# Schedule positions of the last quarter's layernorm, transposes, gating and ranking among the shared-FFN blocks of a GNN and mixture-of-experts kernel

A Trainium2 kernel in raw Bass, reviewed for correctness before it was run.

## The reference

~~~python
import numpy as np
import jax
import jax.numpy as jnp
def _softmax(x, axis=-1):
    return jax.nn.softmax(x, axis=axis)
def _gelu(x):
    return jax.nn.gelu(x, approximate=True)
def _silu(x):
    return jax.nn.silu(x)
def _sigmoid(x):
    return jax.nn.sigmoid(x)
def _layernorm(x, axis=-1, eps=1e-05):
    m = jnp.mean(x, axis=axis, keepdims=True)
    v = jnp.var(x, axis=axis, keepdims=True)
    return (x - m) / jnp.sqrt(v + eps)
def _scatter_add(tgt, idx, src, axis=0):
    return tgt.at[idx].add(src)
def _segment_sum(src, seg, n):
    return jax.ops.segment_sum(src, seg, n)
kernel_name = 'mk_adj_ffn_d1_adj_r2_495cfe'
def setup_inputs(seed: int=0):
    np.random.seed(seed)
    _w = jnp.asarray
    def _rec_inputs():
        import jax
        import jax.numpy as jnp
        _gk = jax.random.key(seed)
        x = 4.136e-05 + 0.9999 * jax.random.normal(jax.random.fold_in(_gk, 1), (2048, 256), jnp.float32)
        _a = jax.random.bernoulli(jax.random.fold_in(_gk, 2), 0.00195312, (2048, 2048))
        _a = jnp.logical_or(_a, jnp.swapaxes(_a, -1, -2))
        _af = _a.astype(jnp.float32)
        adj = _af
        return (x, adj)
    x, adj = _rec_inputs()
    def _L0_gnn_setup():
        import jax, jax.numpy as jnp
        import numpy as np
        N = 8192
        D_IN = 256
        D_OUT = 256
        AVG_DEG = 32.0
        key = jax.random.key(seed)
        k1, k2, k3, k4 = jax.random.split(key, 4)
        p = AVG_DEG / N
        adjacency = (jax.random.uniform(k1, (N, N)) < p).astype(jnp.float32)
        adjacency = jnp.maximum(adjacency, adjacency.T)
        node_degree = jnp.sum(adjacency, axis=1, keepdims=True) + 1.0
        x = jax.random.normal(k2, (N, D_IN), dtype=jnp.float32)
        W = jax.random.normal(k3, (D_IN, D_OUT), dtype=jnp.float32) * (1.0 / np.sqrt(D_IN))
        b = jax.random.normal(k4, (D_OUT,), dtype=jnp.float32) * 0.01
        return {'x': x, 'adjacency': adjacency, 'node_degree': node_degree, 'W': W, 'b': b}
    _L0_gnn_all = _L0_gnn_setup()
    _L0_gnn_in = {k: v for k, v in _L0_gnn_all.items() if k in ('W', 'b')}
    del _L0_gnn_all
    def _L0_ffn_setup():
        import jax, jax.numpy as jnp
        import numpy as np
        E = 8
        K = 1
        D = 256
        I = 1024
        B, T = (2, 1024)
        key = jax.random.key(seed)
        ks = jax.random.split(key, 7)
        s = 0.02
        x = jax.random.normal(ks[0], (B, T, D), jnp.float32)
        gate_w = jax.random.normal(ks[1], (E, D), jnp.float32) * s
        w1 = jax.random.normal(ks[2], (E, I, D), jnp.float32) * s
        w2 = jax.random.normal(ks[3], (E, D, I), jnp.float32) * s
        w3 = jax.random.normal(ks[4], (E, I, D), jnp.float32) * s
        sw1 = jax.random.normal(ks[5], (I, D), jnp.float32) * s
        sw2 = jax.random.normal(ks[6], (D, I), jnp.float32) * s
        return {'x': x, 'gate_w': gate_w, 'w1': w1, 'w2': w2, 'w3': w3, 'sw1': sw1, 'sw2': sw2}
    _L0_ffn_all = _L0_ffn_setup()
    _L0_ffn_in = {k: v for k, v in _L0_ffn_all.items() if k in ('gate_w', 'w1', 'w2', 'w3', 'sw1', 'sw2')}
    del _L0_ffn_all
    return {'x': x, 'adj': adj, 'L0_gnn_W': _L0_gnn_in['W'], 'L0_gnn_b': _L0_gnn_in['b'], 'L0_ffn_gate_w': _L0_ffn_in['gate_w'], 'L0_ffn_w1': _L0_ffn_in['w1'], 'L0_ffn_w2': _L0_ffn_in['w2'], 'L0_ffn_w3': _L0_ffn_in['w3'], 'L0_ffn_sw1': _L0_ffn_in['sw1'], 'L0_ffn_sw2': _L0_ffn_in['sw2']}
def reference(x, adj, L0_gnn_W, L0_gnn_b, L0_ffn_gate_w, L0_ffn_w1, L0_ffn_w2, L0_ffn_w3, L0_ffn_sw1, L0_ffn_sw2):
    import jax
    import jax.numpy as jnp
    def _L0_gnn_ref(x, adjacency, node_degree, W, b):
        import jax, jax.numpy as jnp
        import numpy as np
        N = 8192
        D_IN = 256
        D_OUT = 256
        AVG_DEG = 32.0
        n = adjacency.shape[0]
        a_hat = adjacency + jnp.eye(n, dtype=adjacency.dtype)
        dinv = jax.lax.rsqrt(node_degree)
        a_norm = dinv * a_hat * dinv
        pooled = a_norm @ x + x
        return jax.nn.relu(pooled @ W + b)
    def _L0_ffn_ref(x, gate_w, w1, w2, w3, sw1, sw2):
        import jax, jax.numpy as jnp
        import numpy as np
        E = 8
        K = 1
        D = 256
        I = 1024
        B, T = (2, 1024)
        xf = x.reshape(-1, D)
        logits = xf @ gate_w.T
        wts, idx = jax.lax.top_k(logits, K)
        wts = jax.nn.softmax(wts, axis=-1)
        comb = jnp.einsum('nke,nk->ne', jax.nn.one_hot(idx, E, dtype=xf.dtype), wts)
        h = jax.nn.silu(jnp.einsum('nd,eid->nei', xf, w1)) * jnp.einsum('nd,eid->nei', xf, w3)
        y = jnp.einsum('nei,edi->nd', h * comb[:, :, None], w2)
        y = y + jax.nn.gelu(xf @ sw1.T, approximate=False) @ sw2.T
        return y.reshape(x.shape)
    deg = jnp.maximum((adj != 0).astype(jnp.float32).sum(-1), 1.0)
    x = x + _L0_gnn_ref(_layernorm(x, axis=-1), adj, deg[..., None], L0_gnn_W, L0_gnn_b)
    x = x + _L0_ffn_ref(_layernorm(x, axis=-1)[None], L0_ffn_gate_w, L0_ffn_w1, L0_ffn_w2, L0_ffn_w3, L0_ffn_sw1, L0_ffn_sw2)[0]
    return x
_drawn_inputs = setup_inputs
def setup_inputs(seed=0):
    import zlib
    import numpy as np
    out = dict(_drawn_inputs(seed))
    spreads = {}
    factors = {'L0_gnn_b': 8.0}
    for name, (base, spread) in spreads.items():
        noise = np.random.default_rng([zlib.crc32(name.encode()), seed]).standard_normal(out[name].shape)
        drawn = base * np.exp(spread * noise) if base else spread * noise
        out[name] = jnp.asarray(drawn.astype(out[name].dtype))
    for name, factor in factors.items():
        out[name] = (out[name] * factor).astype(out[name].dtype)
    return out
~~~

## The kernel before

This version passed the check below.

Parts that the change does not touch are left out, as marked.

~~~python
from contextlib import ExitStack
import concourse.bass as bass
from concourse import mybir
F32 = mybir.dt.float32
F32R = mybir.dt.float32r
BF16 = mybir.dt.bfloat16
I32 = mybir.dt.int32
U32 = mybir.dt.uint32
ALU = mybir.AluOpType
ACT = mybir.ActivationFunctionType
AX_X = mybir.AxisListType.X
P = 128
BANK = 512
EPS = 1e-5
def gnn_moe(nc, x_in, adj_t, w_in, b_in, gate_t, experts, sw1_t, sw2_t, out):
    N, D = x_in.shape
    E = gate_t.shape[1]
    I = sw1_t.shape[1]
    NT = N // P
    KD = D // P
    NI = I // P
    QT = BANK // P
    NQ = NT // QT
    CJ = 2
    NC = NT // CJ
    RAW = 4
    TURN = NT - 4
    AR = 4
    HALF = 2 * P
    NB = 2 * NQ * NI
    STEPS = NT + E - 1
    WCOL = experts.shape[2]
    W2AT = 2 * KD * I
    EC = 12
    ECW = WCOL // EC
    ER = 4
    EP = [0, W2AT // 4, W2AT, WCOL]
    EUP = W2AT // ECW
    IH = I // BANK
    assert KD == 2 and IH == 2 and NT == NQ * QT and RAW % 2 == 0 and NC % RAW == 0
    ROW = D + 2
    sorted_x = nc.dram_tensor("sorted_x", (STEPS * P, ROW), F32, kind="Internal").ap()
    base = (nc.sbuf_base + 31) // 32 * 32
    top = [base]
    size = {F32: 4, F32R: 4, BF16: 2, I32: 4, U32: 4}
    def place(name, shape, dtype, at=None):
        n = size[dtype]
        for k in shape[1:]:
            n *= k
        n = (n + 31) // 32 * 32
        where = top if at is None else at
        t = nc.alloc_sbuf_tensor_at(name, shape, dtype, offset=where[0])
        where[0] += n
        assert where[0] <= nc.sbuf_usable_end, (name, where[0])
        return t
    resid = place("resid", [P, NT, D], F32)
    y_at = [top[0]]
    rows = place("rows", [P, NT, ROW], F32)
    norm = rows[:, :, 0:D]
    xfT_hi = place("xfT_hi", [P, 2, KD, BANK], F32R)
    xfT_lo = place("xfT_lo", [P, 2, KD, BANK], F32R)
    y_rows = place("y_rows", [P, STEPS, D], F32, y_at)
    assert y_at[0] <= top[0]
    gel = place("gel", [P, 2, HALF], F32)
    gel_hi = place("gel_hi", [P, 2, HALF], F32R)
    gel_lo = place("gel_lo", [P, 2, HALF], F32R)
    xs = place("xs", [P, 2, D], F32)
    xsT_hi = place("xsT_hi", [P, KD, P], F32R)
    xsT_lo = place("xsT_lo", [P, KD, P], F32R)
    ident = place("ident", [P, P], F32)
    ident_r = place("ident_r", [P, P], F32R)
    ones = place("ones", [P, P], BF16)
    before = place("before", [P, P], BF16)
    gate_r = place("gate_r", [P, KD, HALF], F32R)
    gate_raw = place("gate_raw", [P, KD, E], F32)
    e_less = place("e_less", [P, NT, E], F32)
    k128 = place("k128", [P, E, NT], F32)
    s_iota = place("s_iota", [P, STEPS, E], F32)
    upto = place("upto", [P, E, E], F32)
    eps = place("eps", [P, 1], F32)
    stats = place("stats", [P, QT, 6], F32)
    mv = place("mv", [P, QT, 2], F32)
    rstd = place("rstd", [P, QT], F32)
    std = place("std", [P, QT], F32)
    deg = place("deg", [P, QT], F32)
    dinv2 = place("dinv2", [P, QT], F32)
    logit = place("logit", [P, NT, E], F32)
    top1 = place("top1", [P, NT], F32)
    choice = place("choice", [P, NT], F32)
    hot = place("hot", [P, NT, E], F32)
    hot_b = place("hot_b", [P, NT, E], BF16)
    rank = place("rank", [P, NT, E], F32)
    r_a = place("r_a", [P, NT, E], F32)
    scan = place("scan", [P, 2, NT // 2 + NT, E], F32)
    tiles = place("tiles", [P, E], F32)
    ends = place("ends", [P, E], F32)
    ebase = place("ebase", [P, E], F32)
    r_e = place("r_e", [P, E, NT], F32)
    r_s = place("r_s", [P, STEPS, E], F32)
    pos_f = place("pos_f", [P, NT], F32)
    pos = place("pos", [P, NT], U32)
    step_f = place("step_f", [P, STEPS], F32)
    step_chunks = place("step_chunks", [P, STEPS], I32)
    step_i = place("step_i", [P, STEPS], I32)
    step_slot = place("step_slot", [P, STEPS], I32)
    end_i = place("end_i", [P, E], I32)
    table_use = place("table_use", [P, 1], F32)
    wt_e = place("wt_e", [P, STEPS], F32)
    wt_r = place("wt_r", [P, STEPS], F32)
    meta = place("meta", [P, STEPS, 2], F32)
    row_wt = place("row_wt", [P, STEPS], F32)
    row_token = place("row_token", [P, STEPS], U32)
    sw_at = [top[0]]
    sw1_hi = place("sw1_hi", [P, KD, I], F32R)
    sw1_lo = place("sw1_lo", [P, KD, I], F32R)
    sw2_r = place("sw2_r", [P, NI, 2, D], F32R)
    sil = place("sil", [P, I], F32, sw_at)
    hid = place("hid", [P, I], F32, sw_at)
    hidT_hi = place("hidT_hi", [P, NI, P], F32R, sw_at)
    hidT_lo = place("hidT_lo", [P, NI, P], F32R, sw_at)
    assert sw_at[0] <= top[0]
    zero_at = [top[0]]
    eraw = place("eraw", [P, ER, ECW], F32)
    zeros = place("zeros", [P, ROW], F32, zero_at)
    front = [top[0]]
    ering = place("ering", [P, 2, 2, WCOL], F32R)
    zz = place("zz", [P, NT, 2, D], F32R, front)
    araw = place("araw", [P, RAW, CJ, BANK], F32, front)
    a_hi = place("a_hi", [P, AR, BANK], F32R, front)
    a_lo = place("a_lo", [P, AR, BANK], F32R, front)
    sw1_raw = place("sw1_raw", [P, KD, I], F32, front)
    sw2_raw = place("sw2_raw", [P, NI, D], F32, front)
    w_raw = place("w_raw", [P, KD, D], F32, front)
    w_hi = place("w_hi", [P, KD, D], F32R, front)
    w_lo = place("w_lo", [P, KD, D], F32R, front)
    bias = place("bias", [P, D], F32, front)
    agg_at = [front[0]]
    xnT_hi = place("xnT_hi", [P, 2, KD, P], F32R, front)
    xnT_lo = place("xnT_lo", [P, 2, KD, P], F32R, front)
    agg = place("agg", [P, QT, D], F32, agg_at)
    count = place("count", [P, 2, CJ, BANK], BF16, front)
    assert front[0] <= top[0], (front[0], top[0])
    LAST = (NQ - 2) * 2 * NI
    STD_AT, XF_AT, GATE_AT, RANKS_AT = 6, 10, 12, 14
    DVE_AT = 20
    with ExitStack() as ctx:
        bank = [ctx.enter_context(nc.psum_tensor(f"bank{i}", [P, BANK], F32)) for i in range(8)]
        def xf_bank(q, b):
            return bank[(0 if q == NQ - 1 else 4) + b]
        def logit_bank(q, b):
            return bank[(0 if q == NQ - 1 else 6) + b]
        def shared_bank(hq, k):
            return bank[(6 if hq % 2 else 2) + k]
        def sem(name):
            return ctx.enter_context(nc.semaphore(name))
        x_loaded = [sem(f"x_loaded{g}") for g in range(NQ)]
        bias_loaded = sem("bias_loaded")
        w_loaded = sem("w_loaded")
        shared_loaded = sem("shared_loaded")
        gate_loaded = sem("gate_loaded")
        adj_loaded = [sem(f"adj_loaded{r}") for r in range(RAW)]
        pad_zeroed = sem("pad_zeroed")
        consts = sem("consts")
        pool_self = sem("pool_self")
        dve_consts = sem("dve_consts")
        split_hi = sem("split_hi")
        split_lo = sem("split_lo")
        dve_self = sem("dve_self")
        var_ready = sem("var_ready")
        std_ready = sem("std_ready")
        ln_ready = sem("ln_ready")
        xnT_ps = sem("xnT_ps")
        xnT_hi_ok = sem("xnT_hi_ok")
        xnT_lo_ok = sem("xnT_lo_ok")
        z_ps = sem("z_ps")
        z_hi_ok = sem("z_hi_ok")
        z_ok = sem("z_ok")
        z_copied = sem("z_copied")
        bias_added = sem("bias_added")
        adj_hi_ok = sem("adj_hi_ok")
        adj_lo_ok = sem("adj_lo_ok")
        adj_counted = sem("adj_counted")
        agg_tile = sem("agg_tile")
        agg_sum = sem("agg_sum")
        deg_ps = sem("deg_ps")
        dinv_ok = sem("dinv_ok")
        agg_copied = sem("agg_copied")
        agg_free = sem("agg_free")
        xfT_ps = sem("xfT_ps")
        xfT_hi_ok = sem("xfT_hi_ok")
        xfT_lo_ok = sem("xfT_lo_ok")
        logit_ps = sem("logit_ps")
        logit_ok = sem("logit_ok")
        sh_ps = sem("sh_ps")
        sh_gelu = sem("sh_gelu")
        sh_hi = sem("sh_hi")
        sh_lo = sem("sh_lo")
        sh_used = sem("sh_used")
        sh_free = sem("sh_free")
        hot_ok = sem("hot_ok")
        rank_ps = sem("rank_ps")
        routed = sem("routed")
        top1_ok = sem("top1_ok")
        exp_ok = sem("exp_ok")
        scattered = sem("scattered")
        ehi_first = [sem(f"ehi_first{h}") for h in range(3)]
        ehi_loaded = [sem(f"ehi_loaded{h}") for h in range(3)]
        eraw_loaded = [sem(f"eraw_loaded{s}") for s in range(ER)]
        elo_ok = sem("elo_ok")
        xs_loaded = [sem(f"xs_loaded{s}") for s in range(2)]
        xsT_ps = sem("xsT_ps")
        xsT_hi_ok = sem("xsT_hi_ok")
        xsT_lo_ok = sem("xsT_lo_ok")
        up_ps = sem("up_ps")
        silu_ok = sem("silu_ok")
        hid_ok = sem("hid_ok")
        hidT_ps = sem("hidT_ps")
        hidT_hi_ok = sem("hidT_hi_ok")
        hidT_lo_ok = sem("hidT_lo_ok")
        steps_done = sem("steps_done")
        y_copied = sem("y_copied")
        y_ok = sem("y_ok")
        meta_loaded = sem("meta_loaded")
        token_ok = sem("token_ok")
        x2_stored = sem("x2_stored")
        out_stored = sem("out_stored")
        def acc(it):
            return bank[it]
        def two_tiles(xfT, q, b):
            return xfT[:, q % 2, :, b * HALF:(b + 1) * HALF].rearrange("p k (t n) -> p t k n", t=2)
        block = ctx.enter_context(nc.Block())
        @block.sync
        def _(sp):
            def rows_of_x(g):
                sp.dma_start(resid[:, g * QT:(g + 1) * QT, :],
                             x_in[g * QT * P:(g + 1) * QT * P, :].rearrange("(t p) d -> p t d", p=P)
                             ).then_inc(x_loaded[g], 16)
            def chunk(q, c, n):
                if n is not None:
                    sp.wait_ge(adj_lo_ok, (n - RAW + 1) * CJ)
                    sp.wait_ge(adj_counted, (n - RAW + 1) * CJ)
                src = adj_t[c * CJ * P:(c + 1) * CJ * P, bass.ds(q * BANK, BANK)]
                sp.dma_start(araw[:, c % RAW, :, :], src.rearrange("(j p) i -> p j i", p=P)
                             ).then_inc(adj_loaded[c % RAW], 16)
            rows_of_x(0)
            for c in range(NC):
                if c + 1 < NQ:
                    rows_of_x(c + 1)
                chunk(0, c, c if c >= RAW else None)
            with sp.Fori(1, NQ) as q:
                for c in range(NC):
                    chunk(q, c, q * NC + c)
            sp.wait_ge(pad_zeroed, 16)
            for e in range(E):
                for c in range(EC):
                    n = e * EC + c
                    if n >= ER:
                        sp.wait_ge(elo_ok, n - ER + 1)
                    sp.dma_start(eraw[:, c % ER, :], experts[e, :, c * ECW:(c + 1) * ECW]
                                 ).then_inc(eraw_loaded[c % ER], 16)
        @block.gpsimd
        def _(pool):
            selfs = [0]
            def then_wait(ins):
                selfs[0] += 1
                ins.then_inc(pool_self, 1)
                pool.wait_ge(pool_self, selfs[0])
            then_wait(pool.memset(ident[:], 0.0))
            pool.affine_select(out=ident[:], in_=ident[:], compare_op=ALU.not_equal, fill=1.0, base=0,
                               pattern=[[-1, P]], channel_multiplier=1).then_inc(consts, 1)
            then_wait(pool.memset(zeros[:], 0.0))
            pool.memset(zeros[:, D:D + 1], float(2 * NT * P)).then_inc(consts, 1)
            pool.iota(rows[:, :, D:D + 1], pattern=[[P, NT], [0, 1]], base=0, channel_multiplier=1,
                      allow_small_or_imprecise_dtypes=True).then_inc(consts, 1)
            then_wait(pool.memset(ones[:], 1.0))
            pool.affine_select(out=before[:], in_=ones[:], compare_op=ALU.is_gt, fill=0.0, base=0,
                               pattern=[[1, P]], channel_multiplier=-1).then_inc(consts, 1)
            then_wait(pool.memset(upto[:], 1.0))
            pool.affine_select(out=upto[:], in_=upto[:], compare_op=ALU.is_ge, fill=0.0, base=0,
                               pattern=[[1, E], [-1, E]], channel_multiplier=0).then_inc(consts, 1)
            pool.iota(e_less[:], pattern=[[0, NT], [1, E]], base=-E, channel_multiplier=0,
                      allow_small_or_imprecise_dtypes=True).then_inc(consts, 1)
            pool.iota(k128[:], pattern=[[0, E], [P, NT]], base=0, channel_multiplier=0,
                      allow_small_or_imprecise_dtypes=True).then_inc(consts, 1)
            pool.iota(s_iota[:], pattern=[[1, STEPS], [0, E]], base=0, channel_multiplier=0,
                      allow_small_or_imprecise_dtypes=True).then_inc(consts, 1)
            def adj_lows(q, first, last):
                for j in range(first, last):
                    adj_low(j % (RAW * CJ), q * NT + j)
            def adj_low(u, n):
                pool.wait_ge(adj_hi_ok, n + 1)
                pool.tensor_tensor(a_lo[:, u % AR, :], araw[:, u // CJ, u % CJ, :],
                                   a_hi[:, u % AR, :].bitcast(F32), ALU.subtract).then_inc(adj_lo_ok, 1)
            def first_lows():
                pool.wait_ge(bias_loaded, 16)
                for t in range(NT):
                    adj_low(t % (RAW * CJ), t)
                    pool.wait_ge(z_copied, t + 1)
                    pool.tensor_tensor(norm[:, t, :], norm[:, t, :], bias[:], ALU.add).then_inc(bias_added, 1)
            def shared_lows(first, n):
                if n == 0:
                    return
                def one(u, m):
                    pool.wait_ge(sh_hi, m + 1)
                    pool.tensor_tensor(gel_lo[:, u, :], gel[:, u, :], gel_hi[:, u, :].bitcast(F32),
                                       ALU.subtract).then_inc(sh_lo, 1)
                if n == 2:
                    for u in range(2):
                        one(u, first + u)
                else:
                    with pool.Fori(0, n // 2) as m:
                        for u in range(2):
                            one(u, m * 2 + (first + u))
            def expert_high(e, slot, h, loaded=ehi_loaded):
                src = experts[bass.ds(e, 1), :, :].rearrange("a p n -> (a p) n")
                pool.dma_start(ering[:, slot, 0, EP[h]:EP[h + 1]], src[:, EP[h]:EP[h + 1]]
                               ).then_inc(loaded[h], 16)
            def expert(e, slot, last=None):
                if last is not None:
                    pool.wait_ge(xsT_ps, last)
                    expert_high(e, slot, 0)
                    expert_high(e, slot, 1)
                for c in range(EC):
                    if c * ECW == EP[2] // 2 and last is not None:
                        pool.wait_ge(steps_done, last)
                        expert_high(e, slot, 2)
                    if c * ECW in EP:
                        pool.wait_ge(ehi_loaded[EP.index(c * ECW)], e * 16)
                    pool.wait_ge(eraw_loaded[c % ER], (e * (EC // ER) + (c // ER + 1)) * 16)
                    pool.tensor_tensor(ering[:, slot, 1, c * ECW:(c + 1) * ECW], eraw[:, c % ER, :],
                                       ering[:, slot, 0, c * ECW:(c + 1) * ECW].bitcast(F32),
                                       ALU.subtract).then_inc(elo_ok, 1)
            first_lows()
            adj_lows(1, 0, AR)
            for q in range(1, NQ):
                adj_lows(q, AR, NT)
                if q < NQ - 1:
                    shared_lows((q - 1) * 2 * NI, NI)
                    for j in range(AR):
                        adj_lows(q + 1, j, j + 1)
                        shared_lows((q - 1) * 2 * NI + NI + j * NI // AR, NI // AR)
            shared_lows(LAST, 2)
            pool.wait_ge(agg_free, NT)
            for h in range(3):
                expert_high(0, 0, h, ehi_first)
                shared_lows(LAST + 2 + 2 * h, 2)
            shared_lows(LAST + 8, XF_AT - 6)
            pool.wait_ge(ln_ready, 2 * NT)
            for h in range(3):
                expert_high(1, 1, h)
                shared_lows(LAST + XF_AT + 2 + 2 * h, 2)
            shared_lows(LAST + XF_AT + 8, DVE_AT - XF_AT - 8)
            pool.wait_ge(pad_zeroed, 16)
            pool.wait_ge(routed, 2)
# ... lines 355 to 373 left out
        def _(act):
# ... lines 375 to 405 left out
            LATER = (6, 9)
# ... lines 407 to 461 left out
            for q in range(1, NQ):
# ... lines 463 to 476 left out
                if q < NQ - 1:
                    shared_blocks((q - 1) * 2 * NI, NI)
                    for j in range(AR):
                        adj_highs(q + 1, j, j + 1)
                        shared_blocks((q - 1) * 2 * NI + NI + j * NI // AR, NI // AR)
            shared_blocks(LAST, STD_AT)
            stds(2 * NQ - 1)
            shared_blocks(LAST + STD_AT, XF_AT - STD_AT)
            xfT_highs(NQ - 1)
            shared_blocks(LAST + XF_AT, 4 * NI - XF_AT)
            def load_rows(s, u, dep):
                if dep is not None:
# ... lines 489 to 537 left out
        def _(dve):
# ... lines 539 to 708 left out
            ZT = NT // 2
# ... lines 710 to 802 left out
        def _(pe):
# ... lines 804 to 947 left out
            for q in range(1, NQ):
# ... lines 949 to 952 left out
                if q < NQ - 1:
                    shared((q - 1) * 2 * NI, 2 * NI, {1: degrees_read(q)})
            shared(LAST, 4 * NI, {1: degrees_read(NQ - 1), XF_AT: lambda: xf_transposes(NQ - 1), GATE_AT: lambda: gate(NQ - 1),
                                  RANKS_AT: ranks})
            def rows_transpose(u, loads):
                pe.wait_ge(xs_loaded[u], loads * 16)
# ... lines 959 to 1025 left out
def kernel(x, adj, L0_gnn_W, L0_gnn_b, L0_ffn_gate_w, L0_ffn_w1, L0_ffn_w2, L0_ffn_w3, L0_ffn_sw1, L0_ffn_sw2):
# ... lines 1027 to 1047 left out
    args = [nc.dram_tensor(k, v.shape, mybir.dt.from_np(v.dtype), kind="ExternalInput").ap()
            for k, v in arrays.items()]
    out = nc.dram_tensor("out", np.asarray(x).shape, F32, kind="ExternalOutput").ap()
# ... lines 1051 to 1054 left out
~~~

## The change

The last quarter's layernorm, its transposes, the gate logits and the rank computation are slotted between the remaining shared-FFN blocks so that their latency hides behind matmul work. The change moves these slots one or two blocks earlier: the standard deviation from block 6 to 4, the transposes from 10 to 9, the gate from 12 to 11 and the ranks from 14 to 13. Routing should finish sooner, so the expert phase can begin earlier. No arithmetic, buffer or semaphore is added.

~~~diff
--- before.py
+++ after.py
@@ -140,9 +140,9 @@
     agg = place("agg", [P, QT, D], F32, agg_at)
     count = place("count", [P, 2, CJ, BANK], BF16, front)
     assert front[0] <= top[0], (front[0], top[0])
     LAST = (NQ - 2) * 2 * NI
-    STD_AT, XF_AT, GATE_AT, RANKS_AT = 6, 10, 12, 14
+    STD_AT, XF_AT, GATE_AT, RANKS_AT = 4, 9, 11, 13
     DVE_AT = 20
     with ExitStack() as ctx:
         bank = [ctx.enter_context(nc.psum_tensor(f"bank{i}", [P, BANK], F32)) for i in range(8)]
         def xf_bank(q, b):
~~~

## The check

The check is the build for the chip, then a run in the instruction-level simulator with its race detector on. The run must end, and the outputs must be finite and agree with the reference within bounds. The ways it can end:

A. it passes
B. a data race: two accesses to the same memory (SBUF, PSUM or DRAM) that nothing orders, a PSUM bank conflict among them
C. a semaphore race: a wait that different increments can meet, or an increment or clear that is not ordered with a wait and can change what the wait sees
D. deadlock or hang: instructions wait on each other for ever, whether the build finds the cycle, the simulator stops, or the run times out
E. NaN or inf turns up in an output or on the way
F. wrong values: finite, but they differ from the reference by more than the check allows
G. a read of memory that was never written or still holds another tile's data, or an access out of bounds
H. the build refuses the kernel: no space, an operand or instruction that the hardware rules do not allow, or a check of the builder such as low-precision accumulation
I. the chip stops the program with an error

## The review, before the run

**Sizes.** `NT` = 16, `NQ` = 4, `NI` = 8, so `LAST = (NQ - 2) * 2 * NI` = 32. The final stretch is blocks 32 to 63. `DVE_AT` stays 20, so the Pool engine should supply `gel_lo` for blocks 32 to 51. The Vector engine, by its name, takes over at 52.

**Who uses the constants.** `XF_AT` is not only a hook on the PE. It also sets trip counts in Pool (`shared_lows(LAST + 8, XF_AT - 6)` and `shared_lows(LAST + XF_AT + 8, DVE_AT - XF_AT - 8)`). It sets trip counts in Activation too (`shared_blocks(LAST + STD_AT, XF_AT - STD_AT)` and `shared_blocks(LAST + XF_AT, 4 * NI - XF_AT)`).

**Least trusted place: `shared_lows` with an odd count.** Apart from n = 0 and n = 2, it runs `with pool.Fori(0, n // 2) as m` over pairs. An odd n such as 3 loses its last block, and no assert guards it.

- Before, `XF_AT` = 10: the counts are 2, then 3×2, then 4, then 3×2, then 2. That is 20 blocks, all even.
- After, `XF_AT` = 9: `XF_AT - 6` = 3, so `Fori(0, 1)` does labels 40 and 41 and drops 42. The three pairs are labelled 43 to 48. `DVE_AT - XF_AT - 8` = 3, so labels 49 and 50 run and 51 is dropped.
- Pool therefore issues 2+6+2+6+2 = 18 subtractions, not 20. If all 32 earlier ones happened, `sh_lo` ends Pool's part at 50 where 52 is due.

**Do the shifted labels corrupt data first?** Label 43 runs with u = 0, so it uses slot 0, which holds block 42. It waits for `sh_hi` >= 44, one block more than needed. Slot order is still alternating, so each subtraction works on the next block in turn, only under a stricter wait. Here the stricter wait cannot open a race by itself. It either passes, if the PE runs one up-projection ahead, or stalls already at this point.

**What happens at the shortage.** The PE's down-projection of block 50 needs the 51st low part. Pool has gone on to `pool.wait_ge(pad_zeroed, 16)` and `pool.wait_ge(routed, 2)` and issues no more shared lows. The Vector engine's first low, for block 52, needs slot 0 of `gel` to be refilled. With two slots, that refill must wait until block 50 has its low part. So PE and Activation wait on Pool's missing increment, and Vector on PE. Nothing breaks the circle.

**Activation.** Its counts become 4, 5 and 23. If the hidden `shared_blocks` is paired like `shared_lows`, it loses two more blocks and stalls at least as soon. If it handles odd counts, the Pool shortage alone is enough.

**Checked and found harmless:**

- PE hooks: odd keys already occur (`{1: degrees_read(q)}`), so 9, 11 and 13 are plausible positions.
- `pool.wait_ge(ln_ready, 2 * NT)` now comes after blocks 32 to 41. The PE reaches its hook at index 9 without needing more from Pool, so this wait is not itself the circle.
- `ering` slot 1 over the front region is still behind `ln_ready`; slot 0 is still behind `agg_free`.
- PSUM banks: `xf_bank` and `logit_bank` for the last quarter remain banks 0 and 1, and the shared banks remain 2, 3, 6 and 7. The move changes no bank.
- Order std < transposes < gate < ranks is kept.
- SBUF placement, dtypes and arithmetic are unchanged, and `Fori(0, 1)` is a legal loop.

**Remaining doubt.** Hidden Activation, Vector or PE code could choose a bank or slot by label rather than by parity. A race could then be reported before the stall. A hidden parity assert would refuse the build.

Chances: A 3%, B 4%, C 2%, D 86%, E 0.5%, F 2%, G 1%, H 1%, I 0.5%.

Forecast: D.

## The result

The version deadlocked.

~~~text
DeadlockException: Deadlock detected!
simulate(): machine quiescent with 46 timeline(s) still parked — deadlock:
  core 0 I-1667: parked on SemWait { wait: SyncWait { sync_type: semaphore, id: 145, ant_name: Some("sh_gelu"), wait_mode: sem_ge_reg, wait_value: None, wait_reg: Some("Activation_tmp_1659") }, receive_overhead_ns: 4 }
  core 0 I-2290: parked on SemWait { wait: SyncWait { sync_type: semaphore, id: 142, ant_name: Some("logit_ps"), wait_mode: sem_ge_imm, wait_value: Some(4), wait_reg: None }, receive_overhead_ns: 7 }
  core 0 I-2291: parked on DeviceAcquire { device: Engine { engine: DVE, component: WAIT_STAGE }, role: OTHER, parts: DeviceParts { mask: 65535, mode: 0 } }
  core 0 I-2293: parked on DeviceAcquire { device: Engine { engine: DVE, component: WAIT_STAGE }, role: OTHER, parts: DeviceParts { mask: 65535, mode: 0 } }
  core 0 I-2294: parked on DeviceAcquire { device: Engine { engine: DVE, component: WAIT_STAGE }, role: OTHER, parts: DeviceParts { mask: 65535, mode: 0 } }
  core 0 I-2296: parked on DeviceAcquire { device: Engine { engine: DVE, component: WAIT_STAGE }, role: OTHER, parts: DeviceParts { mask: 65535, mode: 0 } }
  core 0 I-251: parked on SemWait { wait: SyncWait { sync_type: semaphore, id: 166, ant_name: Some("elo_ok"), wait_mode: sem_ge_imm, wait_value: Some(1), wait_reg: None }, receive_overhead_ns: 0 }
  core 0 I-4095: parked on DeviceAcquire { device: Engine { engine: PE, component: WAIT_STAGE }, role: OTHER, parts: DeviceParts { mask: 65535, mode: 0 } }
  core 0 I-4095: parked on SemWait { wait: SyncWait { sync_type: semaphore, id: 147, ant_name: Some("sh_lo"), wait_mode: sem_ge_imm, wait_value: Some(41), wait_reg: None }, receive_overhead_ns: 29 }
  core 0 I-4096: parked on DeviceAcquire { device: Engine { engine: PE, component: WAIT_STAGE }, role: OTHER, parts: DeviceParts { mask: 65535, mode: 0 } }
  core 0 I-4097: parked on DeviceAcquire { device: Engine { engine: PE, component: WAIT_STAGE }, role: OTHER, parts: DeviceParts { mask: 65535, mode: 0 } }
  core 0 I-4098: parked on DeviceAcquire { device: Engine { engine: PE, component: WAIT_STAGE }, role: OTHER, parts: DeviceParts { mask: 65535, mode: 0 } }
  core 0 I-4100: parked on DeviceAcquire { device: Engine { engine: PE, component: WAIT_STAGE }, role: OTHER, parts: DeviceParts { mask: 65535, mode: 0 } }
  core 0 I-4101: parked on DeviceAcquire { device: Engine { engine: PE, component: WAIT_STAGE }, role: OTHER, parts: DeviceParts { mask: 65535, mode: 0 } }
[cut]
~~~

## The repair

A later version passed the same check. Against the failing version:

~~~diff
--- before.py
+++ after.py
@@ -135,19 +135,19 @@
     w_lo = place("w_lo", [P, KD, D], F32R, front)
     bias = place("bias", [P, D], F32, front)
     agg_at = [front[0]]
     xnT_hi = place("xnT_hi", [P, 2, KD, P], F32R, front)
     xnT_lo = place("xnT_lo", [P, 2, KD, P], F32R, front)
     agg = place("agg", [P, QT, D], F32, agg_at)
     count = place("count", [P, 2, CJ, BANK], BF16, front)
     assert front[0] <= top[0], (front[0], top[0])
     LAST = (NQ - 2) * 2 * NI
-    STD_AT, XF_AT, GATE_AT, RANKS_AT = 4, 9, 11, 13
+    STD_AT, XF_AT, GATE_AT, RANKS_AT = 6, 10, 11, 13
     DVE_AT = 20
     with ExitStack() as ctx:
         bank = [ctx.enter_context(nc.psum_tensor(f"bank{i}", [P, BANK], F32)) for i in range(8)]
         def xf_bank(q, b):
             return bank[(0 if q == NQ - 1 else 4) + b]
         def logit_bank(q, b):
             return bank[(0 if q == NQ - 1 else 6) + b]
         def shared_bank(hq, k):
             return bank[(6 if hq % 2 else 2) + k]
~~~

## Why

**The fault.** `XF_AT` is a trip count as well as a position, and the change makes it odd. `STD_AT, XF_AT, GATE_AT, RANKS_AT = 4, 9, 11, 13` enters trip counts on two engines; Pool's loop walks the shared blocks in pairs. With `NQ` = 4 and `NI` = 8, `LAST` is 32.

**Activation, in code order.** Its calls become `shared_blocks(32, 4)`, the last `stds`, `shared_blocks(36, 5)`, `xfT_highs`, `shared_blocks(41, 23)`. The body of `shared_blocks` is left out. Pool's counterpart runs `pool.Fori(0, n // 2)` over pairs. If `shared_blocks` does the same, the call with 5 covers 36 to 39 and drops block 40. The next call starts at label 41 with only 40 blocks done. Its first gelu is then the 41st, while a wait written from the label asks for 42.

That matches the first parked line: `sh_gelu`, mode `sem_ge_reg`, register `Activation_tmp_1659`. By the semaphore's name and that register, Activation waits for an increment that it owes itself. The value is not printed.

**Pool.** Before this point Pool has lowered blocks 32 and 33, then 34 to 39 between the expert loads. The next call is `shared_lows(LAST + 8, XF_AT - 6)`, that is (40, 3). Its first step is `pool.wait_ge(sh_hi, m + 1)`, which asks for 41.

**PE.** It is parked on `sh_lo` >= 41, the low part of block 40. Having passed the waits for earlier blocks, it shows that `sh_lo` stands at 40. Pool's only wait for label 40 is `sh_hi`, so `sh_hi` has not reached 41 either. The chain therefore stops above Pool. Pool's own lost block, 42, had not yet been reached; had `shared_blocks` handled odd counts, `sh_lo` would have reached at least 42.

**Downstream.**
- The Vector engine is parked on `logit_ps` >= 4. Four is the number of quarters, and the PE's last gate hook sits at index 11, beyond block 40.
- The wait `elo_ok` >= 1 is the sync engine's for its fifth chunk (n = 4). It needs the Vector engine's first expert subtraction, which comes after that wait on `logit_ps`.

**The repair.** By the counts, `XF_AT` back at 10 is the cure. With `STD_AT` 6 the Activation counts are 6, 4 and 22. Pool's two counts that depend on `XF_AT` become 4 and 2. All are even, so every block runs and labels equal counts again.

`GATE_AT` 11 and `RANKS_AT` 13 stay as in the failing version and pass, so they do not cause the deadlock by themselves. `STD_AT` 4 with `XF_AT` 10 would also give even counts (4, 6, 22), so its return to 6 is not needed for parity (not run). Nothing is silenced, but Pool's loop can still drop a block on an odd count. An assert that n is even would guard it (not run).

**Not settled.** The body of `shared_blocks`, the register's value and Pool's own parked line are not printed. No run changes `XF_AT` alone.

## On a chip

Yes: the missing increment does not depend on the simulator, so the engines would wait on a chip until the execute times out. This rests on the code's counts and on the Trainium skill, "Debugging Trainium Hangs", which names unsatisfiable semaphore waits as a usual cause of kernel hangs; no chip run is shown.

## The review in hindsight

The letter and the cause were right. The deciding step was to treat `XF_AT` as a trip count and put 9 into `shared_lows(LAST + 8, XF_AT - 6)`, where `n // 2` loses a block.

The place was wrong. "The PE's down-projection of block 50 needs the 51st low part" put the stop ten blocks late; the tool shows the PE waiting for the 41st. The review had already listed Activation's counts as 4, 5 and 23, yet it followed only Pool's loss.

It wrote "If the hidden `shared_blocks` is paired like `shared_lows`, it loses two more blocks and stalls at least as soon", but did not work out at which block. The visible call `shared_blocks(LAST + STD_AT, XF_AT - STD_AT)` gives (36, 5). Under that same assumption it drops block 40, before Pool's 42. How `shared_blocks` waits on `sh_gelu` was in lines left out above, so the self-wait could not be read there.

## What to carry to other kernels

When a schedule constant changes, list every place where it is a trip count or a difference of trip counts, not only where it marks a position. A loop over `n // 2` pairs can drop the last item of an odd n without complaint, so put the new numbers in and check parity, or assert it. Where waits are computed from labels and increments from executed trips, one dropped trip makes every later wait on that count ask for one too many. Work through all engines that share the constant, because the first to fall short sets where the deadlock shows.
